# A change to a kernel

A Trainium2 kernel in raw Bass. Each change is traced through the code before it is run; then its result is given, and at the end why.

## The inputs

From the reference program:

~~~python
kernel_name = 'mk_gnn_resnorm_d4_gnn_r32_1c2ccd'
~~~

The reference program's inputs, by name, type and shape:

~~~text
x: float32 [50000, 64]
src: int32 [50000]
dst: int32 [50000]
edge_type_8: int32 [50000]
edge_weight1: float32 [50000, 1]
L1_gnn_W: float32 [8, 64, 64]
L2_gnn_eW1: float32 [129, 128]
L2_gnn_eb1: float32 [128]
L2_gnn_eW2: float32 [128, 128]
L2_gnn_eb2: float32 [128]
L2_gnn_nW1: float32 [192, 128]
L2_gnn_nb1: float32 [128]
L2_gnn_nW2: float32 [128, 64]
L2_gnn_nb2: float32 [64]
L3_gnn_W1: float32 [64, 64]
L3_gnn_b1: float32 [64]
L3_gnn_W2: float32 [64, 64]
L3_gnn_b2: float32 [64]
L3_gnn_W_emb: float32 [64, 64]
L3_gnn_b_emb: float32 [64]
~~~

## The kernel

This version passes the check below. Parts that the changes do not touch are left out, as marked.

~~~python
import numpy as np
import concourse.bass as bass
from concourse import mybir
# ... lines 4 to 9 stand in the diff
AX = mybir.AxisListType
P = 128
N = 50000
D = 64
HID = 128
REL = 8
QUAD = 4
QUADS = 98
ROUNDS = QUADS // 2
QE = QUAD * P
FULLQ = N // QE
RESTQ = N - FULLQ * QE
T = QUADS * QUAD
NR = P * T
PADKEY = NR - 1
NA = NR + P
CH = 28
CHUNKS = T // CH
CROUNDS = CHUNKS // 2
CW = CH * D
LASTP = P - 1
# ... lines 31 to 36 left out
def bc(ap, shape):
    return ap.to_broadcast(shape)
def flip128(nc, out, a, ident):
    return nc.tensor.matmul(out, a, ident, is_transpose=True, start=True, stop=True)
def clear(nc, sems):
    with nc.Block() as block:
        @block.gpsimd
# ... lines 44 to 52 stand in the diff
    return table[0:NR, :].rearrange("(p t) f -> p (t f)", p=P)[:, bass.ds(c * CW, CW)]
def one_hot(nc, K, high, low, columns, hot_high, hot_low):
    for j in range(QUAD):
# ... lines 56 to 58 left out
def edge_pass(nc, label, K, sources, key, sums, width, kind, zero=(), weights=None, degrees=False):
    ng = len(sources)
    nt = len(sums)
    with ExitStack() as ctx:
        def sb(name, shape, dt=F32):
            return ctx.enter_context(nc.sbuf_tensor(f"{label}_{name}", shape, dt))
        def ps(name, shape):
            return ctx.enter_context(nc.psum_tensor(f"{label}_{name}", shape, F32))
        sems = []
        def sem(name):
            sems.append(K["semaphore"](f"edge_{name}"))
            return sems[-1]
# ... lines 71 to 75 left out
        same = [sb(f"same{h}", [P, QUAD, P]) for h in range(2)]
        sidx = [sb(f"sidx{h}", [P, QUAD], I32) for h in range(2)]
        total = [sb(f"total{h}", [P, QUAD, width]) for h in range(2)]
        earlier = sb("earlier", [P, QUAD])
        scratch = sb("scratch", [P, P])
        away = sb("away", [P, QUAD])
        step = sb("step", [P, QUAD])
# ... lines 83 to 89 left out
        s_same = sem("same")
# ... lines 91 to 96 left out
        s_turn = sem("turn")
# ... lines 98 to 106 left out
        if kind == "mlp":
            s_ew = [sem(f"ew{h}") for h in range(2)]
            s_pt = sem("pt")
# ... lines 110 to 119 left out
            s_b2 = sem("b2")
            p_t = ps("p_t", [P, QE])
            p_1 = ps("p_1", [P, QE])
# ... lines 123 to 126 left out
            s_root = sem("root")
# ... lines 128 to 131 left out
        block = inner.enter_context(nc.Block())
# ... lines 133 to 136 left out
        def _(sp):
# ... lines 138 to 146 left out
            def body(i, first, last):
                for h in range(2):
                    q = i * 2 + h
                    if kind == "mlp":
                        if not first:
                            sp.wait_ge(s_p1, q - 1)
                        load_weights(q, h, RESTQ if last and h == 1 else QE)
                    if zero and h == 1 and not last:
                        if not first:
                            sp.wait_ge(s_sum, q - 2)
                        clear_piece(i)
# ... lines 158 to 184 left out
            def body(i, first, last):
                for h in range(2):
                    q = i * 2 + h
                    scatters = not (first and h == 0)
                    if scatters:
                        pool.wait_ge(s_sidx, q)
                        pool.wait_ge(s_total, q)
                    if not last:
                        pool.wait_ge(s_gidx, q + 3)
                        if kind == "rel":
                            pool.wait_ge(s_z, 4 * q + 4)
                        elif kind == "mlp":
                            pool.wait_ge(s_pt, q + 1)
                        else:
                            pool.wait_ge(s_sum, q + 1)
                        if not scatters:
                            pool.sem_inc(s_turn, 1)
                    for j in range(QUAD):
                        if scatters:
                            scatter_tile(q - 1, 1 - h, j, first and h == 1)
                        if not last:
                            gather_tile(h, j)
# ... lines 207 to 220 left out
            def hand_over(q, h, fresh):
                dve.wait_ge(s_cnt, 7 * q + 7)
                if not fresh:
                    scattered(dve, q)
                nc.vector.tensor_copy(sidx[h][:, :], target[h][:, :]).then_inc(s_sidx, 1)
                if kind == "mlp":
                    dve.wait_ge(s_sum, q + 1)
                    nc.vector.tensor_copy(total[h][:, :, :], p_sum[h][:, :, 0:width]).then_inc(s_total, 1)
# ... lines 229 to 297 left out
                nc.vector.tensor_scalar(K["dinv"][:, :], p_deg[:, 0:T], 1.0, None, ALU.add).then_inc(s_root, 1)
# ... lines 299 to 301 left out
        def _(pe):
            def spread(h):
                for j in range(QUAD):
                    last = nc.tensor.matmul(p_key[h][:, j, :], bc(keys[h][:, j:j + 1], [P, P]),
# ... lines 306 to 309 left out
            def body(i, first, last):
                for h in range(2):
# ... lines 312 to 329 left out
                        nc.tensor.matmul(p_1[:, :], weights["W1"][:, :], ht[:, :], start=True, stop=False)
# ... lines 331 to 343 left out
                    if kind == "rel":
                        def finish(j):
                            pe.wait_ge(s_ztb, 4 * q + j + 1)
                            for c in range(4):
                                mm = nc.tensor.matmul(p_sum[h][:, j, 0:D], ztb[j % 2][:, c, :],
                                                      weights["W"][:, c, :], start=c == 0, stop=c == 3)
                            return mm
                        for j in range(QUAD):
# ... lines 352 to 354 left out
                            for c in range(4):
                                mm = nc.tensor.matmul(
# ... lines 357 to 363 left out
                    else:
                        if degrees:
                            pe.wait_ge(s_hot, q + 1)
                            for j in range(QUAD):
                                mm = nc.tensor.matmul(p_deg[:, 0:T], hot_high[h][:, j, :], hot_low[h][:, j, :],
                                                      start=first and h == 0 and j == 0,
                                                      stop=last and h == 1 and j == QUAD - 1)
                            mm.then_inc(s_deg, 1)
                        message = e2 if kind == "mlp" else rows[h]
                        for j in range(QUAD):
                            mm = nc.tensor.matmul(p_sum[h][:, j, 0:width], same[h][:, j, :],
                                                  message[:, j, :], start=True, stop=True)
                        mm.then_inc(s_sum, 1)
            rounds(pe, ROUNDS, body)
        @block.scalar
        def _(act):
            def hand_over(q, h, fresh):
                act.wait_ge(s_sum, q + 1)
                if not fresh:
                    scattered(act, q)
                nc.scalar.copy(total[h][:, :, :], p_sum[h][:, :, 0:width]).then_inc(s_total, 1)
# ... lines 385 to 390 stand in the diff
                            nc.scalar.copy(ztb[j % 2][:, :, :], p_zt[j % 2][:, :, :]).then_inc(s_ztb, 1)
                    if kind == "mlp":
                        act.wait_ge(s_pt, q + 1)
                        if not (first and h == 0):
                            act.wait_ge(s_p1, q)
                        nc.scalar.copy(ht[:, :], p_t[:, :]).then_inc(s_ht, 1)
# ... lines 397 to 399 left out
                        nc.scalar.activation(e1[:, :], p_1[:, :], ACT.Silu,
                                             bias=weights["b1"][:, 0:1]).then_inc(s_e1, 1)
                        act.wait_ge(s_b2, q + 1)
# ... lines 403 to 410 stand in the diff
            if degrees:
                act.wait_ge(s_root, 1)
                nc.scalar.activation(K["dinv"][:, :], K["dinv"][:, :], ACT.Sqrt).then_inc(s_root, 1)
        inner.close()
        clear(nc, sems)
def prepare(nc, K, src, dst, rel, x, xp, y0, sums):
    with ExitStack() as ctx:
        def sb(name, shape, dt=F32):
            return ctx.enter_context(nc.sbuf_tensor(f"pre_{name}", shape, dt))
        sems = []
        def sem(name):
            sems.append(ctx.enter_context(nc.semaphore(f"pre_{name}")))
            return sems[-1]
        lists = (("src", src, PADKEY), ("dst", dst, PADKEY), ("rel", rel, 0))
        raw = [sb(f"raw_{n}", [QUADS, QE], I32) for n, _, _ in lists]
        rawf = [sb(f"rawf_{n}", [QUADS, QE]) for n, _, _ in lists]
# ... lines 427 to 432 left out
        sparei = sb("sparei", [P, 1], I32)
        hot_high = [sb(f"hot_high{h}", [P, QUAD, P], F16) for h in range(2)]
# ... lines 435 to 440 stand in the diff
        s_raw = sem("raw")
        s_x = sem("x")
        s_xp = sem("xp")
        s_y = sem("y")
        s_y0 = sem("y0")
# ... lines 446 to 452 stand in the diff
        s_v = sem("v")
        s_hot = sem("hot")
        s_deg = sem("deg")
        s_max = sem("max")
        s_root = sem("root")
        inner = ctx.enter_context(ExitStack())
        block = inner.enter_context(nc.Block())
        @block.gpsimd
        def _(pool):
            nc.gpsimd.memset(K["ident"][:, :], 0.0).then_inc(s_const, 1)
            nc.gpsimd.memset(K["before"][:, :], 1.0).then_inc(s_const, 1)
            pool.wait_ge(s_const, 2)
            nc.gpsimd.affine_select(out=K["ident"][:, :], in_=K["ident"][:, :],
                                    compare_op=ALU.not_equal, fill=1.0, base=0, pattern=[[-1, P]],
                                    channel_multiplier=1).then_inc(s_const, 1)
            nc.gpsimd.affine_select(out=K["before"][:, :], in_=K["before"][:, :],
                                    compare_op=ALU.is_gt, fill=0.0, base=0, pattern=[[-1, P]],
                                    channel_multiplier=1).then_inc(s_const, 1)
            nc.gpsimd.iota(iotai[:, :], [[1, T]], base=0, channel_multiplier=0).then_inc(s_const, 1)
            nc.gpsimd.iota(sparei[:, :], [[1, 1]], base=NR, channel_multiplier=1).then_inc(s_const, 1)
        @block.sync
        def _(sp):
# ... lines 475 to 481 left out
            for a in range(0, T * D, XW):
                for p0, p1 in ((0, 112), (112, LASTP)):
                    sp.dma_start(rows[p0:p1, a:a + XW], full[p0:p1, a:a + XW]).then_inc(s_x, 16)
            sp.dma_start(rows[LASTP:P, 0:LASTT * D],
                         x[LASTP * T:N, :].rearrange("(a n) f -> a (n f)", a=1)).then_inc(s_x, 16)
            sp.wait_ge(s_x, 16 * (2 * XPARTS + 1))
            to = xp.rearrange("(p t) f -> p (t f)", p=P)
            for n in range(XPARTS):
                sp.dma_start(to[:, n * XW:(n + 1) * XW], rows[:, n * XW:(n + 1) * XW]).then_inc(s_xp, 16)
            sp.wait_ge(s_zero, 1)
            for table in sums:
                flat = table.rearrange("(p t) f -> p (t f)", p=P)
                for a in range(0, flat.shape[1], PIECE):
                    sp.dma_start(flat[:, a:a + PIECE], K["zero"][:, :]).then_inc(s_clear, 16)
            to = y0.rearrange("(p t) f -> p (t f)", p=P)
            for n in range(XPARTS):
                sp.wait_ge(s_y, n + 1)
                sp.dma_start(to[:, n * XW:(n + 1) * XW], rows[:, n * XW:(n + 1) * XW]).then_inc(s_y0, 16)
            sp.wait_ge(s_y0, 16 * XPARTS)
# ... lines 501 to 506 stand in the diff
            nc.vector.memset(K["zero"][:, :], 0.0).then_inc(s_zero, 1)
            nc.vector.memset(K["eps"][:, :], EPS)
# ... lines 509 to 516 left out
            for n, name in enumerate(("src", "dst", "rel")):
                dve.wait_ge(s_pt, n + 1)
# ... lines 519 to 543 left out
            def body(i, first, last):
                for h in range(2):
                    q = i * 2 + h
                    if not first:
                        dve.wait_ge(s_deg, q - 1)
                    one_hot(nc, K, high[0], low[0], bass.ds(q, 1), hot_high[h], hot_low[h]).then_inc(s_hot, 1)
            rounds(dve, ROUNDS, body)
# ... lines 551 to 554 left out
            nc.vector.reciprocal(K["dis"][:, :], K["dis"][:, :]).then_inc(s_v, 1)
            dve.wait_ge(s_v, v + 2)
            nc.vector.tensor_tensor(K["dis"][:, :], K["dis"][:, :], present[:, :], ALU.mult).then_inc(s_v, 1)
            dve.wait_ge(s_v, v + 3)
            dve.wait_ge(s_xp, 16 * XPARTS)
            for n in range(XPARTS):
# ... lines 561 to 572 stand in the diff
            for n in range(3):
                pe.wait_ge(s_rawf, n + 1)
                for j in range(QUAD):
                    mm = flip128(nc, p_t[n][:, j, 0:QUADS], rawf[n][:, j * P:(j + 1) * P],
                                             K["ident"][0:QUADS, 0:QUADS])
                mm.then_inc(s_pt, 1)
            def body(i, first, last):
                for h in range(2):
                    q = i * 2 + h
                    pe.wait_ge(s_hot, q + 1)
                    for j in range(QUAD):
                        mm = nc.tensor.matmul(p_deg[:, 0:T], hot_high[h][:, j, :], hot_low[h][:, j, :],
                                              start=first and h == 0 and j == 0,
                                              stop=last and h == 1 and j == QUAD - 1)
                    mm.then_inc(s_deg, 1)
# ... lines 588 to 593 stand in the diff
            nc.scalar.activation(K["dis"][:, :], K["dis"][:, :], ACT.Sqrt).then_inc(s_root, 1)
        inner.close()
        clear(nc, sems)
def node_pass(nc, label, K, kind, ins, outs, weights=None, copy=None):
# ... lines 598 to 604 stand in the diff
        def sb(name, shape, dt=F32):
            return ctx.enter_context(nc.sbuf_tensor(f"{label}_{name}", shape, dt))
        def ps(name, shape):
            return ctx.enter_context(nc.psum_tensor(f"{label}_{name}", shape, F32))
        sems = []
        def sem(name):
# ... lines 611 to 621 stand in the diff
        s_done = sem("done")
        s_v = sem("v")
        s_w = sem("w")
        s_value = sem("value")
        s_c = sem("c")
        s_sq = sem("sq")
# ... lines 628 to 641 stand in the diff
            s_p = sem("p")
# ... lines 643 to 664 stand in the diff
                for n in of:
                    w = widths[n]
                    sp.dma_start(got[n][h][:, :, :].rearrange("p t f -> p (t f)"),
                                 ins[n][0:NR, :].rearrange("(p t) f -> p (t f)", p=P)[:, bass.ds(c * (CH * w), CH * w)]
                                 ).then_inc(signal[h], 16)
            def store(c, h):
                sp.wait_ge(s_done, c + 1)
                for n, table in enumerate(outs):
                    of = result[n][h][:, :, :].rearrange("p t f -> p (t f)")
                    if kind != "conv2":
                        sp.dma_start(chunk_of(table, c), of).then_inc(s_out[h], 16)
                        continue
                    full, tail = table
                    to = full[0:LASTP * T, :].rearrange("(p t) f -> p (t f)", p=LASTP)
                    sp.dma_start(to[0:112, bass.ds(c * CW, CW)], of[0:112, :]).then_inc(s_out[h], 16)
                    sp.dma_start(to[112:LASTP, bass.ds(c * CW, CW)], of[112:LASTP, :]).then_inc(s_out[h], 16)
                    sp.dma_start(tail.rearrange("(a t) f -> a (t f)", a=1)[:, bass.ds(c * CW, CW)],
                                 of[LASTP:P, :]).then_inc(s_out[h], 16)
                if copy is not None:
                    sp.dma_start(chunk_of(copy, c), of).then_inc(s_out[h], 16)
            load(0, 0, range(early), s_in)
            load(0, 0, range(early, len(ins)), s_late)
            if copy is not None:
                sp.dma_start(copy[NR:NA, :], K["zero"][:, 0:D]).then_inc(s_tail, 16)
            def body(i, first, last):
                for h in range(2):
                    c = i * 2 + h
# ... lines 692 to 698 stand in the diff
                                sp.wait_ge(s_value, c)
# ... lines 700 to 706 stand in the diff
            rounds(sp, CROUNDS, body)
            store(CHUNKS - 1, 1)
            for h in range(2):
                sp.wait_ge(s_out[h], 16 * stores * CROUNDS)
            if copy is not None:
                sp.wait_ge(s_tail, 16)
            if kind == "conv2":
                full, tail = outs[0]
                sp.dma_start(full[LASTP * T:N, :].rearrange("(a n) f -> a (n f)", a=8),
                             tail[0:LASTT, :].rearrange("(a n) f -> a (n f)", a=8)).then_inc(s_tail, 16)
                sp.wait_ge(s_tail, 16)
        @block.vector
        def _(dve):
            def scale_of(name, c):
                return bc(K[name][:, bass.ds(c * CH, CH)].unsqueeze(2), [P, CH, D])
# ... lines 722 to 728 stand in the diff
                if kind == "norm0":
                    v = value[h][:, :, :]
                    nc.vector.tensor_tensor(v, g[1], g[2], ALU.add).then_inc(s_v, 1)
                    dve.wait_ge(s_v, 2 * c + 1)
                    nc.vector.tensor_tensor(v, v, scale_of("dis", c), ALU.mult).then_inc(s_v, 1)
                    dve.wait_ge(s_v, 2 * c + 2)
                    nc.vector.tensor_tensor(v, v, g[0], ALU.add).then_inc(s_value, 1)
# ... lines 736 to 803 stand in the diff
                                     bias=K["eps"][:, 0:1]).then_inc(s_std, 1)
            def to_sbuf(i, k, first):
                m, c, h, b, n = place(i, k)
# ... lines 807 to 827 stand in the diff
                    m, c, h, b, n = place(i, k)
                    if not (last and k == NS - 1):
                        to_sbuf(i, k + 1, first)
                    if kind == "mlp":
                        act.wait_ge(s_p, m + 1)
                        if not (first and k < 2):
# ... lines 834 to 854 stand in the diff
                return
            def flip(i, k, first):
                m, c, h, b, n = place(i, k)
                if n == 0:
# ... lines 859 to 878 stand in the diff
                pe.wait_ge(s_t, m + 1)
# ... lines 880 to 904 stand in the diff
                    if not (last and k == NS - 1):
                        flip(i, k + 1, first)
                    if kind == "mlp":
                        first_product(i, k, first)
                        if not (first and k == 0):
# ... lines 910 to 916 stand in the diff
                second_product(CROUNDS - 1, NS - 1, False)
        inner.close()
        clear(nc, sems)
def gnn(nc, x, src, dst, rel, ew, W, eW1, eb1, eW2, eb2, nW1, nb1, nW2, nb2, W1, b1, W2, b2, We, be, out):
# ... lines 921 to 926 left out
    x3 = table("x3")
    y3 = table("y3")
    y4 = table("y4")
    tail = table("out_tail", T)
# ... lines 931 to 933 left out
    sums3 = [table(f"sums3_{n}", NA) for n in range(2)]
    sums4 = [table(f"sums4_{n}", NA) for n in range(2)]
    with ExitStack() as ctx:
        def sb(name, shape, dt=F32):
            return ctx.enter_context(nc.sbuf_tensor(name, shape, dt))
        K = {name: sb(name, shape) for name, shape in (
            ("ident", [P, P]), ("before", [P, P]), ("iota", [P, T]), ("spare", [P, 1]), ("eps", [P, 1]),
            ("src", [P, QUAD, QUADS]), ("dst", [P, QUAD, QUADS]),
            ("rel", [P, QUAD, QUADS]), ("dis", [P, T]), ("dinv", [P, T]), ("zero", [P, PIECE]))}
# ... lines 943 to 954 left out
        we1 = sb("we1", [P, HID])
        we1d = sb("we1d", [1, HID])
# ... lines 957 to 982 stand in the diff
        node_pass(nc, "n1", K, "norm0", [xp] + sums0, [x1], copy=sums1[0])
        edge_pass(nc, "e1", K, [(x1, K["srci"])], K["dst"], sums1, D, "rel", zero=sums2, weights={"W": wrel})
        node_pass(nc, "n2", K, "norm", sums1, [x2])
        edge_pass(nc, "e2", K, [(x2, K["srci"]), (x2, K["dsti"])], K["src"], sums2, HID, "mlp",
# ... lines 987 to 997 stand in the diff
def kernel(**inputs):
    import numpy as _np
# ... lines 1000 to 1014 left out
~~~

## The check

Each version is built for the chip and then run in the instruction-level simulator with its race detector on. The run must end, and the outputs must be finite and agree with the reference within bounds. A version can fail by a data race, a semaphore race, a deadlock, NaN or inf, wrong values, a read of memory that it has not written, or a refusal by the build. The simulator fills memory that was never written with NaN and refuses most reads of bytes that still belong to an earlier tile. The race detector takes semaphore waits and drains, with what follows from them, as order. Queue order serves between TensorE's matmuls and transposes, except in the row-tile case below; on another engine it does not order a compute instruction's write after an earlier compute instruction's read, whatever the distance. It also counts as data races, when nothing orders them, two engines on one PSUM bank and 32-partition quadrant, reads included; two matmuls from different row tiles of one tiling mode into one bank and quadrant; and two Pool instructions in which different Q7 cores both read or both write the same 16 partitions, the cores being counted from each operand's start partition. A wait on an engine's compute instruction covers its earlier compute instructions. Most reads of SBUF or PSUM bytes last written under another tensor's name are refused, padding included.

## Change 1, to the kernel above

~~~diff
--- before.py
+++ after.py
@@ -4,6 +4,7 @@
 from contextlib import ExitStack
 F32 = mybir.dt.float32
 F16 = mybir.dt.float16
+BF16 = mybir.dt.bfloat16
 I32 = mybir.dt.int32
 ALU = mybir.AluOpType
 ACT = mybir.ActivationFunctionType
@@ -44,9 +45,10 @@
         def _(pool):
             for s in sems:
                 pool.sem_clear(s)
-def rounds(eng, count, body):
-    body(0, True, False)
-    with eng.Fori(1, count - 1) as i:
+def rounds(eng, count, body, alone=1):
+    for i in range(alone):
+        body(i, i == 0, False)
+    with eng.Fori(alone, count - 1) as i:
         body(i, False, False)
     body(count - 1, False, True)
 def chunk_of(table, c):
@@ -385,6 +387,8 @@
             def body(i, first, last):
                 for h in range(2):
                     q = i * 2 + h
+                    if kind != "mlp" and not (first and h == 0):
+                        hand_over(q - 1, 1 - h, first)
                     if kind == "rel":
                         for j in range(QUAD):
                             act.wait_ge(s_zt, 4 * q + j + 1)
@@ -403,8 +407,6 @@
                         if not (first and h == 0):
                             act.wait_ge(s_sum, q)
                         nc.scalar.activation(e2[:, :, :], biased[:, :, :], ACT.Silu).then_inc(s_e2, 1)
-                    if kind != "mlp" and not (first and h == 0):
-                        hand_over(q - 1, 1 - h, first)
             rounds(act, ROUNDS, body)
             if kind != "mlp":
                 hand_over(QUADS - 1, 1, False)
@@ -435,6 +437,8 @@
         hot_low = [sb(f"hot_low{h}", [P, QUAD, T], F16) for h in range(2)]
         xall = sb("xall", [P, T, D])
         present = sb("present", [P, T])
+        part16 = sb("part16", [3, D], BF16)
+        kept = sb("kept", [3, D])
         p_t = [ctx.enter_context(nc.psum_tensor(f"pre_p_t{k}", [P, QUAD, P], F32)) for k in range(3)]
         p_deg = ctx.enter_context(nc.psum_tensor("pre_p_deg", [P, 512], F32))
         s_padded = sem("padded")
@@ -446,7 +450,8 @@
         s_zero = sem("zero")
         s_clear = sem("clear")
         s_weights = sem("weights")
-        s_inc = sem("inc")
+        s_bias = sem("bias")
+        s_blank = sem("blank")
         s_const = sem("const")
         s_rawf = sem("rawf")
         s_pt = sem("pt")
@@ -501,6 +506,7 @@
             sp.wait_ge(s_clear, 16 * len(sums) * (NA * D // P // PIECE))
         @block.vector
         def _(dve):
+            nc.vector.memset(K["diagonal"][:, :], 0.0).then_inc(s_blank, 1)
             for n, (_, _, pad) in enumerate(lists):
                 nc.vector.memset(raw[n][:, :], pad).then_inc(s_padded, 1)
             nc.vector.memset(xall[96:P, LASTT:T, :], 0.0).then_inc(s_padded, 1)
@@ -561,12 +567,31 @@
                 part = xall[:, n * XC:(n + 1) * XC, :]
                 nc.vector.tensor_tensor(part, part, bc(K["dis"][:, n * XC:(n + 1) * XC].unsqueeze(2), [P, XC, D]),
                                         ALU.mult).then_inc(s_y, 1)
-            resn, rese, inc = K["residuals"]
-            nc.vector.tensor_copy(resn[0:D, :], K["ident"][0:D, 0:D])
-            nc.vector.tensor_copy(inc[0:D, :], K["ident"][0:D, 0:D]).then_inc(s_inc, 1)
-            dve.wait_ge(s_inc, 1)
+            w2e, biases = K["residual"], K["biases"]
             dve.wait_ge(s_weights, 16 * len(K["loads"]))
-            nc.vector.tensor_tensor(rese[:, :], rese[:, :], inc[:, :], ALU.add)
+            nc.vector.tensor_tensor(w2e[D:P, :], w2e[D:P, :], K["ident"][D:P, D:P], ALU.add)
+            nc.vector.memset(K["ones3"][:, :], 1.0)
+            b = 0
+            def step(op):
+                nonlocal b
+                op.then_inc(s_bias, 1)
+                b += 1
+                dve.wait_ge(s_bias, b)
+            for parts, to in biases:
+                if len(parts) > 1:
+                    step(nc.vector.tensor_tensor(parts[0][:, :], parts[0][:, :], parts[1][:, :], ALU.add))
+                rest = parts[0]
+                for r in range(3):
+                    step(nc.vector.tensor_copy(part16[:, :], rest[:, :]))
+                    if r < 2:
+                        step(nc.vector.tensor_tensor(rest[:, :], rest[:, :], part16[:, :], ALU.subtract))
+                    if r == 0:
+                        step(nc.vector.tensor_scalar(kept[:, :], part16[:, :], K["ident"][0:3, 0:1], None, ALU.mult))
+                    else:
+                        step(nc.vector.scalar_tensor_tensor(out=kept[:, :], in0=part16[:, :],
+                                                            scalar=K["ident"][0:3, r:r + 1], in1=kept[:, :],
+                                                            op0=ALU.mult, op1=ALU.add))
+                step(nc.vector.tensor_copy(to[:, :, :], bc(kept[:, :].unsqueeze(1), [3, QUAD, D])))
         @block.tensor
         def _(pe):
             pe.wait_ge(s_const, 6)
@@ -588,6 +613,7 @@
             rounds(pe, ROUNDS, body)
         @block.scalar
         def _(act):
+            act.wait_ge(s_blank, 1)
             for to, of in K["loads"]:
                 act.dma_start(to, of).then_inc(s_weights, 16)
             act.wait_ge(s_max, 1)
@@ -598,7 +624,6 @@
     dense = kind in ("mlp", "conv1", "conv2")
     conv = kind in ("conv1", "conv2")
     normed = kind != "conv1"
-    wide = kind in ("mlp", "conv2")
     NQ = CH // QUAD
     NS = 2 * NQ
     with ExitStack() as ctx:
@@ -611,11 +636,14 @@
             sems.append(K["semaphore"](f"node_{name}"))
             return sems[-1]
         widths = [t.shape[1] for t in ins]
+        late = 1 if kind == "conv2" else 0
+        early = len(ins) - late
         got = [[sb(f"in{n}_{h}", [P, CH, w]) for h in range(2)] for n, w in enumerate(widths)]
         result = [[sb(f"out{n}_{h}", [P, CH, D]) for h in range(2)] for n in range(len(outs))]
         value = [sb(f"value{h}", [P, CH, D]) for h in range(2)]
         s_in = [sem(f"in{h}") for h in range(2)]
         s_late = [sem(f"late{h}") for h in range(2)]
+        s_beside = sem("beside")
         s_out = [sem(f"out{h}") for h in range(2)]
         s_turn = sem("turn")
         s_tail = sem("tail")
@@ -628,14 +656,13 @@
         s_var = sem("var")
         s_std = sem("std")
         s_x3 = sem("x3")
-        cent = sb("cent", [P, CH, D])
+        cent = [sb(f"cent{h}", [P, CH, D]) for h in range(2)]
         sq = sb("sq", [P, CH, D])
         mean = sb("mean", [P, CH])
         var = sb("var", [P, CH])
         std = sb("std", [P, CH])
-        rstd = sb("rstd", [P, CH])
+        rstd = [sb(f"rstd{h}", [P, CH]) for h in range(2)]
         if dense:
-            s_ones = sem("ones")
             s_z = sem("z")
             s_pt = sem("pt")
             s_t = sem("t")
@@ -643,22 +670,23 @@
             s_u = sem("u")
             s_q = sem("q")
             s_o = sem("o")
-            z = [sb(f"z{h}", [P, CH, D]) for h in range(2)] if conv else None
-            flat_a = [sb(f"flat_a{n}", [P, QE]) for n in range(NQ)] if wide else None
-            flat_x = [sb(f"flat_x{n}", [D + 1, QE]) for n in range(NQ)]
-            p_a = [ps(f"p_a{b}", [P, QE]) for b in range(2)] if wide else None
-            p_x = [ps(f"p_x{b}", [P, QE]) for b in range(2)]
-            p_o = [ps(f"p_o{b}", [P, QUAD, P]) for b in range(2)]
+            zx = [sb(f"zx{h}", [P, CH, P if kind == "conv2" else D]) for h in range(2)] if conv else None
+            XQ = QE if kind == "conv2" else QE // 2
+            flat_x = [sb(f"flat_x{n}", [P, XQ]) for n in range(NQ)]
+            p_x = [ps(f"p_x{b}", [P, 512]) for b in range(2)]
+            p_o = [ps(f"p_o{b}", [P, 2 * QUAD, D]) for b in range(2)]
             if kind == "mlp":
+                flat_a = [sb(f"flat_a{n}", [P, QE]) for n in range(NQ)]
                 u = [sb(f"u{b}", [P, QE]) for b in range(2)]
+                p_a = [ps(f"p_a{b}", [P, QE]) for b in range(2)]
                 p_1 = [ps(f"p_1{b}", [P, QE]) for b in range(2)]
         inner = ctx.enter_context(ExitStack())
         block = inner.enter_context(nc.Block())
         stores = 3 if kind == "conv2" else len(outs) + (copy is not None)
-        late = 1 if kind == "conv2" else 0
-        early = len(ins) - late
         def place(i, k):
             return i * NS + k, i * 2 + k // NQ, (k // NQ) % 2, k % 2, k % NQ
+        def slot(j):
+            return slice((j % 2 * 2 + j // 2) * P, (j % 2 * 2 + j // 2 + 1) * P)
         @block.sync
         def _(sp):
             def load(c, h, of, signal):
@@ -692,7 +720,7 @@
                     if not (last and h == 1):
                         if not (first and h == 0):
                             if kind == "mlp":
-                                sp.wait_ge(s_pt, c * NQ)
+                                sp.wait_ge(s_o, c * NQ)
                             elif conv:
                                 sp.wait_ge(s_z, c)
                             else:
@@ -700,7 +728,7 @@
                         load(c + 1, 1 - h, range(early), s_in)
                         if late:
                             if not (first and h == 0):
-                                sp.wait_ge(s_pt, c * NQ)
+                                sp.wait_ge(s_beside, c)
                             load(c + 1, 1 - h, range(early, len(ins)), s_late)
                     if not (first and h == 0):
                         store(c - 1, 1 - h)
@@ -722,7 +750,7 @@
             def before(i, k, first):
                 c = i * 2 + k
                 h = k % 2
-                g = [got[n][h][:, :, :] for n in range(len(ins))]
+                g = [got[n][h][:, :, :] for n in range(early)]
                 if kind == "mlp":
                     return
                 dve.wait_ge(s_in[h], 16 * early * (i + k // 2 + 1))
@@ -736,68 +764,132 @@
                 elif kind == "norm":
                     nc.vector.tensor_tensor(value[h][:, :, :], g[0], g[1], ALU.add).then_inc(s_value, 1)
                 else:
-                    if not (first and k < 2):
+                    if k >= 2:
                         dve.wait_ge(s_pt, (c - 1) * NQ)
-                    v = z[h][:, :, :]
+                    v = zx[h][:, :, 0:D]
                     nc.vector.tensor_tensor(v, g[0], g[1], ALU.add).then_inc(s_v, 1)
                     dve.wait_ge(s_v, c + 1)
                     nc.vector.tensor_tensor(v, v, scale_of("dinv", c), ALU.mult).then_inc(s_z, 1)
-            def center(i, h):
-                c = i * 2 + h
-                if dense:
-                    dve.wait_ge(s_o, (c + 1) * NQ)
-                else:
-                    dve.wait_ge(s_value, c + 1)
+            def means(c, h):
                 nc.vector.tensor_reduce(mean[:, :], value[h][:, :, :], AX.X, ALU.add).then_inc(s_w, 1)
                 dve.wait_ge(s_w, 3 * c + 1)
                 nc.vector.tensor_scalar(mean[:, :], mean[:, :], 1.0 / D, None, ALU.mult).then_inc(s_w, 1)
+            def center(c, h, first):
                 dve.wait_ge(s_w, 3 * c + 2)
-                nc.vector.tensor_tensor(cent[:, :, :], value[h][:, :, :],
+                if not dense and not first:
+                    dve.wait_ge(s_done, c - 1)
+                nc.vector.tensor_tensor(cent[h][:, :, :], value[h][:, :, :],
                                         bc(mean[:, :].unsqueeze(2), [P, CH, D]), ALU.subtract).then_inc(s_c, 1)
-            def norm(i, h, first):
-                c = i * 2 + h
+            def variance(c):
                 dve.wait_ge(s_sq, c + 1)
                 nc.vector.tensor_reduce(var[:, :], sq[:, :, :], AX.X, ALU.add).then_inc(s_var, 1)
+            def scale(c, h):
                 dve.wait_ge(s_std, c + 1)
-                nc.vector.reciprocal(rstd[:, :], std[:, :]).then_inc(s_w, 1)
+                nc.vector.reciprocal(rstd[h][:, :], std[:, :]).then_inc(s_w, 1)
+            def norm(c, h, written):
                 dve.wait_ge(s_w, 3 * c + 3)
-                if not first:
-                    dve.wait_ge(s_out[h], 16 * stores * i)
-                op = nc.vector.tensor_tensor(result[0][h][:, :, :], cent[:, :, :],
-                                             bc(rstd[:, :].unsqueeze(2), [P, CH, D]), ALU.mult)
+                if written is not None:
+                    dve.wait_ge(s_out[h], 16 * stores * written)
+                op = nc.vector.tensor_tensor(result[0][h][:, :, :], cent[h][:, :, :],
+                                             bc(rstd[h][:, :].unsqueeze(2), [P, CH, D]), ALU.mult)
+                op.then_inc(s_x3 if kind == "mlp" else s_done, 1)
+            def scaled(c, h):
+                dve.wait_ge(s_x3, c + 1)
+                nc.vector.tensor_tensor(result[1][h][:, :, :], result[0][h][:, :, :],
+                                        scale_of("dinv", c), ALU.mult).then_inc(s_done, 1)
+            def out_of(i, k, first):
+                m, c, h, b, n = place(i, k)
+                part = slice(n * QUAD, (n + 1) * QUAD)
+                if n == 0:
+                    dve.wait_ge(s_in[h], 16 * early * (i + 1))
+                    if not first:
+                        dve.wait_ge(s_c, c - 1)
+                dve.wait_ge(s_q, m + 1)
+                nc.vector.tensor_tensor(value[h][:, part, :], p_o[b][:, 0:QUAD, :], got[0][h][:, part, :],
+                                        ALU.add).then_inc(s_o, 1)
+            def finish(c, h, n, written):
+                if n == 0:
+                    dve.wait_ge(s_o, (c + 1) * NQ)
+                    means(c, h)
+                if n == 1:
+                    center(c, h, True)
+                if n == 3:
+                    variance(c)
+                if n == 5:
+                    scale(c, h)
+                    norm(c, h, written)
+                if n == 6:
+                    scaled(c, h)
+            def body(i, first, last):
                 if kind == "mlp":
-                    op.then_inc(s_x3, 1)
-                    dve.wait_ge(s_x3, c + 1)
-                    op = nc.vector.tensor_tensor(result[1][h][:, :, :], result[0][h][:, :, :],
-                                                 scale_of("dinv", c), ALU.mult)
-                op.then_inc(s_done, 1)
-            if dense:
-                for n in range(NQ):
-                    op = nc.vector.memset(flat_x[n][D:D + 1, :], 1.0)
-                op.then_inc(s_ones, 1)
-            def body(i, first, last):
+                    for k in range(NS):
+                        m, c, h, b, n = place(i, k)
+                        out_of(i, k, first)
+                        if h == 1:
+                            finish(c - 1, 0, n, None if first else i)
+                        elif not first:
+                            finish(c - 1, 1, n, i - 1 if type(i) is not int or i > 1 else None)
+                    return
                 for h in range(2):
                     c = i * 2 + h
-                    if conv and not (last and h == 1):
-                        before(i, h + 1, first)
-                    if normed:
-                        center(i, h)
-                        if not dense and not (last and h == 1):
-                            before(i, h + 1, first)
-                        norm(i, h, first)
-                    else:
+                    if not normed:
+                        if not last:
+                            before(i, h + 2, first)
                         dve.wait_ge(s_o, (c + 1) * NQ)
                         if not first:
                             dve.wait_ge(s_out[h], 16 * stores * i)
                         nc.vector.tensor_tensor(result[0][h][:, :, :], value[h][:, :, :],
                                                 scale_of("dinv", c), ALU.mult).then_inc(s_done, 1)
+                        continue
+                    if dense:
+                        dve.wait_ge(s_o, (c + 1) * NQ)
+                    else:
+                        dve.wait_ge(s_value, c + 1)
+                    means(c, h)
+                    center(c, h, first)
+                    if dense and not last:
+                        before(i, h + 2, first)
+                    if not dense and not (last and h == 1):
+                        before(i, h + 1, first)
+                    variance(c)
+                    scale(c, h)
+                    if dense:
+                        norm(c, h, None if first else i)
             before(0, 0, True)
-            rounds(dve, CROUNDS, body)
+            if conv:
+                before(0, 1, True)
+            rounds(dve, CROUNDS, body, alone=2 if kind == "mlp" else 1)
+            if kind == "mlp":
+                for n in range(NQ):
+                    finish(CHUNKS - 1, 1, n, CROUNDS - 1)
+        @block.gpsimd
+        def _(pool):
+            if dense and not late:
+                return
+            def body(i, first, last):
+                for h in range(2):
+                    c = i * 2 + h
+                    if late:
+                        pool.wait_ge(s_late[h], 16 * (i + 1))
+                        if not first:
+                            pool.wait_ge(s_pt, (c - 1) * NQ)
+                        pool.sem_inc(s_turn, 1)
+                        nc.gpsimd.tensor_copy(zx[h][:, :, D:P], got[early][h][:, :, :]).then_inc(s_beside, 1)
+                        continue
+                    pool.wait_ge(s_w, 3 * c + 3)
+                    pool.wait_ge(s_c, c + 1)
+                    if not first:
+                        pool.wait_ge(s_out[h], 16 * stores * i)
+                    pool.sem_inc(s_turn, 1)
+                    nc.gpsimd.tensor_tensor(result[0][h][:, :, :], cent[h][:, :, :],
+                                            bc(rstd[h][:, :].unsqueeze(2), [P, CH, D]), ALU.mult
+                                            ).then_inc(s_done, 1)
+            rounds(pool, CROUNDS, body)
         @block.scalar
         def _(act):
-            def square(c):
+            def square(c, h):
                 act.wait_ge(s_c, c + 1)
-                nc.scalar.activation(sq[:, :, :], cent[:, :, :], ACT.Square).then_inc(s_sq, 1)
+                nc.scalar.activation(sq[:, :, :], cent[h][:, :, :], ACT.Square).then_inc(s_sq, 1)
             def root(c):
                 act.wait_ge(s_var, c + 1)
                 nc.scalar.activation(std[:, :], var[:, :], ACT.Sqrt, scale=1.0 / D,
@@ -807,21 +899,20 @@
                 act.wait_ge(s_pt, m + 1)
                 if not (first and k < NQ):
                     act.wait_ge(s_q, m + 1 - NQ)
-                if wide:
-                    w = D if kind == "conv2" else P
-                    nc.scalar.copy(flat_a[n][0:w, :], p_a[b][0:w, :])
-                nc.scalar.copy(flat_x[n][0:D, :], p_x[b][0:D, :]).then_inc(s_t, 1)
+                if kind == "mlp":
+                    nc.scalar.copy(flat_a[n][:, :], p_a[b][:, :])
+                nc.scalar.copy(flat_x[n][:, :], p_x[b][:, 0:XQ]).then_inc(s_t, 1)
             def out_of(i, k, first):
                 m, c, h, b, n = place(i, k)
                 act.wait_ge(s_q, m + 1)
                 if n == 0 and not (first and k < NS):
                     act.wait_ge(s_c if normed else s_done, c - 1)
-                nc.scalar.activation(value[h][:, n * QUAD:(n + 1) * QUAD, :], p_o[b][:, :, 0:D],
+                nc.scalar.activation(value[h][:, n * QUAD:(n + 1) * QUAD, :], p_o[b][:, 0:QUAD, :],
                                      ACT.Relu if kind == "conv1" else ACT.Copy).then_inc(s_o, 1)
             def body(i, first, last):
                 if not dense:
                     for h in range(2):
-                        square(i * 2 + h)
+                        square(i * 2 + h, h)
                         root(i * 2 + h)
                     return
                 for k in range(NS):
@@ -834,21 +925,21 @@
                             act.wait_ge(s_q, m - 1)
                         nc.scalar.activation(u[b][:, :], p_1[b][:, :], ACT.Silu,
                                              bias=weights["b1"][:, 0:1]).then_inc(s_u, 1)
-                    if not (first and k == 0):
+                    if conv and not (first and k == 0):
                         out_of(i, k - 1, first)
                     if normed and not (first and h == 0):
-                        if n == 3:
-                            square(c - 1)
-                        if n == 5:
+                        if n == 2:
+                            square(c - 1, 1 - h)
+                        if n == 4:
                             root(c - 1)
             if dense:
                 to_sbuf(0, 0, True)
             rounds(act, CROUNDS, body)
-            if dense:
+            if conv:
                 out_of(CROUNDS - 1, NS - 1, False)
-                if normed:
-                    square(CHUNKS - 1)
-                    root(CHUNKS - 1)
+            if dense and normed:
+                square(CHUNKS - 1, 1)
+                root(CHUNKS - 1)
         @block.tensor
         def _(pe):
             if not dense:
@@ -859,20 +950,23 @@
                     if kind == "mlp":
                         pe.wait_ge(s_in[h], 16 * early * (i + k // NS + 1))
                     if late:
-                        pe.wait_ge(s_late[h], 16 * late * (i + k // NS + 1))
+                        pe.wait_ge(s_beside, c + 1)
                     if conv:
                         pe.wait_ge(s_z, c + 1)
                 if not (first and k < 2):
                     pe.wait_ge(s_t, m - 1)
                 pe.sem_inc(s_turn, 1)
-                x_of = {"mlp": got[0], "conv1": z, "conv2": got[-1]}[kind]
-                a_of = {"mlp": got[-1], "conv1": None, "conv2": z}[kind]
-                for j in range(QUAD):
+                for j in range(0, QUAD, 1 if kind == "conv2" else 2):
                     t = n * QUAD + j
-                    if wide:
-                        w = D if kind == "conv2" else P
-                        flip128(nc, p_a[b][0:w, j * P:(j + 1) * P], a_of[h][:, t, :], K["ident"][:, :])
-                    mm = flip128(nc, p_x[b][0:D, j * P:(j + 1) * P], x_of[h][:, t, :], K["ident"][:, :])
+                    if kind == "conv2":
+                        of, at = zx[h][:, t, :], j
+                    elif kind == "conv1":
+                        of, at = zx[h][:, t:t + 2, :].rearrange("p t f -> p (t f)"), j // 2
+                    else:
+                        of, at = got[0][h][:, t:t + 2, :].rearrange("p t f -> p (t f)"), j // 2
+                        for jj in (j, j + 1):
+                            flip128(nc, p_a[b][:, slot(jj)], got[1][h][:, n * QUAD + jj, :], K["ident"][:, :])
+                    mm = flip128(nc, p_x[b][:, at * P:(at + 1) * P], of, K["ident"][:, :])
                 mm.then_inc(s_pt, 1)
             def first_product(i, k, first):
                 m, c, h, b, n = place(i, k)
@@ -880,25 +974,28 @@
                 if not (first and k < 2):
                     pe.wait_ge(s_u, m - 1)
                 nc.tensor.matmul(p_1[b][:, :], weights["Wa"][:, :], flat_a[n][:, :], start=True, stop=False)
-                nc.tensor.matmul(p_1[b][:, :], weights["Wx"][:, :], flat_x[n][0:D, :], start=False,
-                                 stop=True).then_inc(s_p, 1)
+                for e in range(2):
+                    mm = nc.tensor.matmul(p_1[b][:, e * 2 * P:(e + 1) * 2 * P],
+                                          weights["Wx"][e * D:(e + 1) * D, :],
+                                          flat_x[n][e * D:(e + 1) * D, :], start=False, stop=e == 1)
+                mm.then_inc(s_p, 1)
             def second_product(i, k, first):
                 m, c, h, b, n = place(i, k)
-                pe.wait_ge(s_t, m + 1)
-                if kind == "mlp":
-                    pe.wait_ge(s_u, m + 1)
+                pe.wait_ge(s_u if kind == "mlp" else s_t, m + 1)
                 if not (first and k < 2):
                     pe.wait_ge(s_o, m - 1)
-                for j in range(QUAD):
-                    part = slice(j * P, (j + 1) * P)
-                    mm = nc.tensor.matmul(p_o[b][:, j, 0:D], flat_x[n][0:D + 1, part],
-                                          weights["res"][0:D + 1, :], start=True, stop=not wide)
-                    if kind == "mlp":
-                        mm = nc.tensor.matmul(p_o[b][:, j, 0:D], u[b][:, part], weights["W2"][:, :],
-                                              start=False, stop=True)
-                    elif kind == "conv2":
-                        mm = nc.tensor.matmul(p_o[b][:, j, 0:D], flat_a[n][0:D, part], weights["W2"][0:D, :],
-                                              start=False, stop=True)
+                nc.tensor.matmul(p_o[b][:, 0:QUAD, :], K["ones3"][:, :], weights["b"][:, :, :],
+                                 start=True, stop=False)
+                if kind == "conv1":
+                    for j in range(0, QUAD, 2):
+                        mm = nc.tensor.matmul(p_o[b][:, j:j + 2, :], flat_x[n][:, j // 2 * P:(j // 2 + 1) * P],
+                                              weights["W"][:, :], start=False, stop=j == QUAD - 2)
+                else:
+                    of = u[b] if kind == "mlp" else flat_x[n]
+                    for j in range(QUAD):
+                        part = slot(j) if kind == "mlp" else slice(j * P, (j + 1) * P)
+                        mm = nc.tensor.matmul(p_o[b][:, j, :], of[:, part], weights["W"][:, :],
+                                              start=False, stop=j == QUAD - 1)
                 mm.then_inc(s_q, 1)
             def body(i, first, last):
                 for k in range(NS):
@@ -910,7 +1007,6 @@
                             second_product(i, k - 1, first)
                     else:
                         second_product(i, k, first)
-            pe.wait_ge(s_ones, 1)
             flip(0, 0, True)
             rounds(pe, CROUNDS, body)
             if kind == "mlp":
@@ -957,26 +1053,28 @@
         we2 = sb("we2", [P, HID])
         be1 = sb("be1", [P, 1])
         be2 = sb("be2", [P, HID])
-        wnx = sb("wnx", [D, HID])
+        wnx = sb("wnx", [P, HID])
         wna = sb("wna", [HID, HID])
         wn2 = sb("wn2", [HID, D])
         bn1 = sb("bn1", [P, 1])
-        w1b = sb("w1b", [D + 1, D])
-        w2 = sb("w2", [D, D])
-        resn = sb("resn", [D + 1, D])
-        rese = sb("rese", [D + 1, D])
-        inc = sb("inc", [D + 1, D])
-        K["residuals"] = (resn, rese, inc)
-        def row(a):
-            return a.rearrange("(a n) -> a n", a=1)
+        w1 = sb("w1", [P, 2 * D])
+        w2e = sb("w2e", [P, D])
+        bias = {name: sb(f"bias_{name}", [3, D]) for name in ("n2", "1", "2", "emb")}
+        bias16 = {name: sb(f"bias16_{name}", [3, QUAD, D], BF16) for name in ("n2", "1", "2")}
+        K["ones3"] = sb("ones3", [3, P], BF16)
+        K["diagonal"] = w1
+        K["residual"] = w2e
+        K["biases"] = (((bias["n2"],), bias16["n2"]), ((bias["1"],), bias16["1"]),
+                       ((bias["2"], bias["emb"]), bias16["2"]))
         def column(a):
             return a.rearrange("(n a) -> n a", a=1)
         loads = ((wrel[:, :, :], W.rearrange("(c r) i h -> (r i) c h", r=2)), (we1[:, :], eW1[0:2 * D, :]),
                  (we1d[:, :], eW1[2 * D:2 * D + 1, :]), (we2[:, :], eW2), (be1[:, :], column(eb1)),
-                 (be2[:, :], eb2.partition_broadcast(P)), (wnx[:, :], nW1[0:D, :]), (wna[:, :], nW1[D:D + HID, :]),
-                 (wn2[:, :], nW2), (bn1[:, :], column(nb1)), (w1b[0:D, :], W1), (w1b[D:D + 1, :], row(b1)),
-                 (w2[:, :], W2), (resn[D:D + 1, :], row(nb2)), (rese[0:D, :], We), (rese[D:D + 1, :], row(b2)),
-                 (inc[D:D + 1, :], row(be)))
+                 (be2[:, :], eb2.partition_broadcast(P)), (wnx[0:D, :], nW1[0:D, :]), (wnx[D:P, :], nW1[0:D, :]),
+                 (wna[:, :], nW1[D:D + HID, :]), (wn2[:, :], nW2), (bn1[:, :], column(nb1)),
+                 (w1[0:D, 0:D], W1), (w1[D:P, D:P], W1), (w2e[0:D, :], W2), (w2e[D:P, :], We),
+                 (bias["n2"][:, :], nb2.partition_broadcast(3)), (bias["1"][:, :], b1.partition_broadcast(3)),
+                 (bias["2"][:, :], b2.partition_broadcast(3)), (bias["emb"][:, :], be.partition_broadcast(3)))
         K["loads"] = loads
         prepare(nc, K, src, dst, rel, x, xp, y0, sums0)
         edge_pass(nc, "e0", K, [(y0, K["dsti"])], K["src"], sums0, D, "plain", zero=sums1[1:], degrees=True)
@@ -987,11 +1085,11 @@
                   zero=sums3[1:],
                   weights={"W1": we1, "w1d": we1d, "W2": we2, "b1": be1, "b2": be2, "ew": ew})
         node_pass(nc, "n3", K, "mlp", [x2] + sums2, [x3, y3], copy=sums3[0],
-                  weights={"Wx": wnx, "Wa": wna, "W2": wn2, "b1": bn1, "res": resn})
+                  weights={"Wx": wnx, "Wa": wna, "b1": bn1, "W": wn2, "b": bias16["n2"]})
         edge_pass(nc, "e3", K, [(y3, K["srci"])], K["dst"], sums3, D, "plain", zero=sums4[1:])
-        node_pass(nc, "n4", K, "conv1", sums3, [y4], copy=sums4[0], weights={"res": w1b})
+        node_pass(nc, "n4", K, "conv1", sums3, [y4], copy=sums4[0], weights={"W": w1, "b": bias16["1"]})
         edge_pass(nc, "e4", K, [(y4, K["srci"])], K["dst"], sums4, D, "plain")
-        node_pass(nc, "n5", K, "conv2", sums4 + [x3], [(out, tail)], weights={"W2": w2, "res": rese})
+        node_pass(nc, "n5", K, "conv2", sums4 + [x3], [(out, tail)], weights={"W": w2e, "b": bias16["2"]})
 _INS = ["x", "src", "dst", "edge_type_8", "edge_weight1", "L1_gnn_W", "L2_gnn_eW1", "L2_gnn_eb1",
         "L2_gnn_eW2", "L2_gnn_eb2", "L2_gnn_nW1", "L2_gnn_nb1", "L2_gnn_nW2", "L2_gnn_nb2",
         "L3_gnn_W1", "L3_gnn_b1", "L3_gnn_W2", "L3_gnn_b2", "L3_gnn_W_emb", "L3_gnn_b_emb"]
~~~

### Trace

1. The diff, in order.
 - `BF16` is added, and `rounds` gets `alone`, peeling that many first trips.
 - Edge pass, ACT: `hand_over(q - 1, ...)` moves ahead of the `ztb` copies (`s_sum`, `s_total`).
 - `prepare`: `part16`, `kept`, `s_bias`, `s_blank`; memset of `w1`; bias splitting; `w2e` gets the identity; the ACT loads wait on `s_blank`.
 - `node_pass` buffers: `cent`, `rstd` doubled; `zx`; `flat_x` narrower except in conv2; `p_o` reshaped; `s_beside`; `s_ones` gone.
 - SP waits become `s_o` (mlp) and `s_beside` (late).
 - DVE: split norm steps, mlp residual add out of PSUM, new `finish` schedule.
 - Pool: new block, copy into `zx[..., D:P]` or final norm multiply.
 - ACT: one copy of `p_x`; square and root one step earlier.
 - PE: paired transposes, split `Wx` product, bias matmul.
 - Weights: `wnx` doubled, `w1` block diagonal, `w2e` stacked, biases of 3 rows.

2. Peeling. CHUNKS = 392/28 = 14, CROUNDS = 7. DVE mlp runs i = 0, 1, a loop 2..5, then 6. `i - 1 if type(i) is not int or i > 1 else None` gives None at i = 1 (chunk 1, first use of slot 1), i-1 in the loop, 5 at i = 6 (chunk 11, five earlier stores on slot 1). The tail passes 6 for chunk 13. The written counts agree.

3. Edge pass: can the earlier `hand_over` lock? At q, ACT waits `s_sum >= q`, the sum of q-1, which needs `ztb` copies up to 4q, made by ACT in trip q-1. `scattered(act, q - 1)` concerns scatters older than that, and Pool needs earlier hand-overs for them. The part of PE's issue order left out does not show a dependence on q's copies. No cycle appears.

4. Bias rows: are they right and ordered? Each `step` increments `s_bias` and waits for it. `part16` holds the rounded rest, `rest` loses it, and `kept` gets it times column r of the identity, so row r ends up with part r. Against `ones3` the sum is the bias. Row tables are loaded before `s_weights` is met. `w1` is zeroed, then ACT waits `s_blank` before loading both diagonal blocks. `w2e[D:P]` and `ident[D:P, D:P]` both start at partition 64. All are written before use.

5. Space. Mlp: `cent` adds 28*64*4 = 7168 bytes and `flat_x` loses 7*1024 = 7168. Conv2: `zx` adds 14336, `cent` 7168, `flat_a` drops 14336, and it stays below mlp. Globals grow about 2.3 KB. PSUM in mlp: `p_x`, `p_o`, `p_a`, `p_1`, two each, 8 banks, as before.

6. DVE buffers. `center(c)` writes `cent[h]` last read by norm(c-2). Mlp: `scaled(c-2)` waited on `s_x3`. Conv2: the `s_w` wait on the reduce of c-1 covers it. Plain norm: `s_done >= c-1` covers Pool's read of `cent` and `rstd`. `square(c-2)` is covered by `s_sq`. In mlp and conv2, `value[h]` is rewritten after `s_c >= c-1`. `sq` is rewritten after `s_c >= c+1`, whose producer follows variance(c-1). These close.

7. Loads and `zx`. Mlp reloads `got` for c+1 after `s_o >= 7c`; the DVE add of chunk c-1 reads `got[0]`, and its transposes come before it through `s_q`, so both are covered. Conv2: Pool and DVE write disjoint halves of `zx[h]` after `s_pt >= 7(c-1)`, chunk c-2 transposed. PE waits `s_beside >= c+1` and `s_z >= c+1`. `s_turn` gains a second incrementing engine, but no printed wait reads it.

8. Deadlock in mlp? ACT squares chunk c-1 at n = 2 and needs center, issued by DVE at n = 1 after the product of n = 1, whose `u` ACT already made. Root at n = 4 needs variance at n = 3; the product of 3 needs `u` of 3, made earlier. `scale` at n = 5 needs root at n = 4. No cycle.

9. Packing of tiles. `slot` maps j = 0, 1, 2, 3 to column blocks 0, 2, 1, 3. The paired transpose puts tiles 0 and 2 on rows 0..63 of `flat_x` and 1 and 3 on rows 64..127. With e = 0 the output columns are 0..255, tiles 0 and 2; with e = 1 they are 256..511, tiles 1 and 3. The values match.

10. How do those two products sit in the array? `weights["Wx"][e * D:(e + 1) * D, :]` and `flat_x[n][e * D:(e + 1) * D, :]` start at partition 0 for e = 0 and 64 for e = 1, each with K = 64. The Trainium skill's TensorE page says the row position follows the operands' start partition, so these are row tiles 0 and 64 of the same 64-row mode. Both write all 128 output partitions of `p_1[b]`, a single 2 KiB bank: same bank, all four quadrants, only the columns differ.

11. Is anything between them? The loop `for e in range(2)` issues them back to back; `mm.then_inc(s_p, 1)` comes only after the second, and PE waits on nothing inside. The Trainium skill's PSUM page says two TensorE writes from different row tiles of one tiling mode into one bank and quadrant raise the collision, and disjoint columns do not help. Queue order does not serve across row tiles. The preceding `Wa` product uses K = 128, another mode, and does not separate the two. This occurs already at m = 0 of n3.

12. Other new products. The bias matmul has K = 3 and is followed by K = 128 ones: modes differ, and the order is that of one queue. Conv1 uses the block-diagonal `w1` with K = 128, conv2 stacks to K = 128; neither pairs row tiles. `start=True` on the bias clears the bank once and the later products add. Clean.

13. Weighing: schedules, counts, values and space hold as far as printed. The one fault is the pair of K = 64 products into `p_1[b]`, certain on every schedule and first met in node pass n3. The forecast is a data race of the PSUM bank kind.

Verdict before the run: it fails with a data race (chance of passing: 10 in 100).

### Result

The version failed with a data race.

~~~text
PsumBankConflict: PSUM bank conflict (core 0): PE WRITE(n3_p_10) and the earlier PE WRITE(n3_p_10) both use PSUM bank 6, partitions 0-31, and nothing orders them: the earlier instruction is PE instruction #6886 and engine PE is only synchronized with PE instructions through #6878. PSUM collision: two Tensor Engine matmuls from different row tiles (stationary operands at SBUF partitions 0 and 64, tiling mode 64x128) write the same PSUM bank quadrant (partitions 0-127 and 0-127) without ordering. The PE array runs different row tiles of one tiling mode concurrently; on trn2 this is NRT error 1004 (PSUM_COLLISION) at 4 or more fp32 columns per matmul and silently wrong sums at 1-2 columns.
Prior Instruction I-4908 :  PE Matmult out=[dt.float32@n3_p_10_set:[[512, 128], [1, 256]]] in=[dt.float32@n3_flat_x0_set:[[256, 64], [1, 256]], dt.float32@wnx_set:[[128, 64], [1, 128]]] start_tensor_calc=False stop_tensor_calc=False tile_size=(64, 128) tile_position=(0, 0) 
Current Instruction I-4909 :  PE Matmult out=[dt.float32@n3_p_10_set+256:[[512, 128], [1, 256]]] in=[dt.float32@n3_flat_x0_set+16384:[[256, 64], [1, 256]], dt.float32@wnx_set+8192:[[128, 64], [1, 128]]] start_tensor_calc=False stop_tensor_calc=True tile_size=(64, 128) tile_position=(64, 0)  update:S[node_p]++1
~~~

## Trying a fix

Steps 10 and 11 found this fault: prior I-4908 (e = 0, partition 0) and current I-4909 (e = 1, partition 64) write bank 6 in tiling mode 64x128; instruction #6886 lies beyond the covered #6878. A completion wait between them can order the pair.

~~~diff
--- before.py
+++ after.py
@@ -677,4 +677,5 @@
             p_o = [ps(f"p_o{b}", [P, 2 * QUAD, D]) for b in range(2)]
             if kind == "mlp":
+                s_half = sem("half")
                 flat_a = [sb(f"flat_a{n}", [P, QE]) for n in range(NQ)]
                 u = [sb(f"u{b}", [P, QE]) for b in range(2)]
@@ -979,4 +980,7 @@
                                           weights["Wx"][e * D:(e + 1) * D, :],
                                           flat_x[n][e * D:(e + 1) * D, :], start=False, stop=e == 1)
+                    if e == 0:
+                        mm.then_inc(s_half, 1)
+                        pe.wait_ge(s_half, m + 1)
                 mm.then_inc(s_p, 1)
             def second_product(i, k, first):
~~~

Each e = 0 product adds one to s_half, and PE waits for m + 1 before e = 1, so the row tiles are ordered; the count fits because m runs through every quad once. The awaited product is already issued, so no lock arises. No buffer grows; one semaphore is added and cleared with the others. The main risk is a hidden fault later in n3, n4 or n5, which the stopped run never reached. Chance of passing: 77 in 100.

The patched version passed the check.

The pass confirms that ordering the two products in `first_product` is enough; no run tested another hunk alone, and the patched version was not run on a chip. The patch cures the fault: `pe.wait_ge(s_half, m + 1)` waits for the completion of the `e = 0` product. It gives up any overlap of the two row tiles. A separate bank for `e = 1` is no ready alternative, since mlp already fills all 8 banks.

## Why change 1 failed

The deciding rule is in the message and on the Trainium skill's PSUM page: different row tiles of one mode may not write one bank and quadrant unordered, and disjoint columns do not help. Before the change there was a single K = 64 product, from partition 0, after the K = 128 `Wa` product. A chip would be harmed too: the page measured error 1004 at 4 or more columns (this kernel on a chip: not run).

The trace in hindsight. The verdict was right; steps 10 and 11 decided it. Step 5 is false in "it stays below mlp". Counting the buffers that differ, per partition, conv2 has `got` 43008, `result` 14336, `zx` 28672 and `flat_x` 14336, in all 100352 bytes. Mlp has 43008, 28672, `flat_a` 14336, `flat_x` 7168 and `u` 4096, in all 97280, taking the two inputs that the code indexes, of widths 64 and 128. Conv2 is larger by 3072. The patched version keeps these sizes and builds, so the space doubt is settled. Step 3 rested on left-out lines of PE and `scattered`; the patched version keeps the moved `hand_over`, which settles it for the simulator.

To carry over. When a change gives matmuls stationary operands on different partition ranges, for example by splitting one matmul into halves, check whether they become different row tiles of one tiling mode that write one PSUM bank and quadrant with no completion wait ordering them; neither queue order nor disjoint columns separate them.
